# # Rescheduling the router of the mixture-of-experts loop: logits, ranking, softmax and the start of the weight broadcast run one chunk ahead, across rounds

A Trainium2 kernel in raw Bass, reviewed for correctness before it was run.

## The reference

~~~python
import numpy as np
import jax
import jax.numpy as jnp
def _softmax(x, axis=-1):
    return jax.nn.softmax(x, axis=axis)
def _gelu(x):
    return jax.nn.gelu(x, approximate=True)
def _silu(x):
    return jax.nn.silu(x)
def _sigmoid(x):
    return jax.nn.sigmoid(x)
def _layernorm(x, axis=-1, eps=1e-05):
    m = jnp.mean(x, axis=axis, keepdims=True)
    v = jnp.var(x, axis=axis, keepdims=True)
    return (x - m) / jnp.sqrt(v + eps)
def _scatter_add(tgt, idx, src, axis=0):
    return tgt.at[idx].add(src)
def _segment_sum(src, seg, n):
    return jax.ops.segment_sum(src, seg, n)
kernel_name = 'mk_adaln_d1_jaxref_r8_123a10'
def setup_inputs(seed: int=0):
    np.random.seed(seed)
    _w = jnp.asarray
    def _L0_attn_setup():
        import jax, jax.numpy as jnp
        import numpy as np
        N_HEAD = 16
        PAGE_SIZE = 32
        ROPE_THETA = 10000.0
        def _rope_tables(T, D, dtype):
            inv = 1.0 / ROPE_THETA ** (np.arange(0, D, 2, dtype=np.float32) / D)
            ang = np.outer(np.arange(T, dtype=np.float32), inv)
            return (jnp.asarray(np.cos(ang), dtype), jnp.asarray(np.sin(ang), dtype))
        def _apply_rope(x, cos, sin):
            x1 = x[..., 0::2]
            x2 = x[..., 1::2]
            c = cos[None, :, None, :]
            s = sin[None, :, None, :]
            out = jnp.stack([x1 * c - x2 * s, x1 * s + x2 * c], axis=-1)
            return out.reshape(x.shape)
        key = jax.random.key(seed)
        ks = jax.random.split(key, 6)
        B, T, E = (2, 256, 128)
        L = E // 2
        sc = lambda fan: 1.0 / np.sqrt(fan)
        return {'x': jax.random.normal(ks[0], (B, T, E), jnp.float32), 'wq': jax.random.normal(ks[1], (E, E), jnp.float32) * sc(E), 'w_down': jax.random.normal(ks[2], (E, L), jnp.float32) * sc(E), 'wk_up': jax.random.normal(ks[3], (L, E), jnp.float32) * sc(L), 'wv_up': jax.random.normal(ks[4], (L, E), jnp.float32) * sc(L), 'wo': jax.random.normal(ks[5], (E, E), jnp.float32) * sc(E)}
    _L0_attn_in = _L0_attn_setup()
    def _L0_ffn_setup():
        import jax, jax.numpy as jnp
        import numpy as np
        B, S, H, F, E, R, TOPK = (4, 256, 128, 512, 4, 4, 2)
        def _more_forward(x, Wg, bg, W1, b1, W2, b2):
            b, s, h = x.shape
            cur = x
            for r in range(R):
                flat = cur.reshape(-1, h)
                logits = flat @ Wg[r] + bg[r]
                vals, idx = jax.lax.top_k(logits, TOPK)
                w = jax.nn.softmax(vals, axis=-1)
                cw = jnp.sum(jax.nn.one_hot(idx, E, dtype=flat.dtype) * w[..., None], axis=1)
                hmid = jax.nn.gelu(jnp.einsum('nh,ehf->enf', flat, W1) + b1[:, None, :])
                y = jnp.einsum('enf,efh->enh', hmid, W2) + b2[:, None, :]
                out = jnp.einsum('ne,enh->nh', cw, y)
                cur = cur + out.reshape(b, s, h)
            return cur
        key = jax.random.key(seed)
        ks = jax.random.split(key, 8)
        scale = 0.02
        return {'x': jax.random.normal(ks[0], (B, S, H), dtype=jnp.float32), 'Wg': jax.random.normal(ks[1], (R, H, E), dtype=jnp.float32) * scale, 'bg': jnp.zeros((R, E), dtype=jnp.float32), 'W1': jax.random.normal(ks[2], (E, H, F), dtype=jnp.float32) * scale, 'b1': jnp.zeros((E, F), dtype=jnp.float32), 'W2': jax.random.normal(ks[3], (E, F, H), dtype=jnp.float32) * scale, 'b2': jnp.zeros((E, H), dtype=jnp.float32)}
    _L0_ffn_in = _L0_ffn_setup()
    _L0_c = _w((lambda *s: np.random.randn(*s).astype(np.float32) * 0.05)(2, 128))
    _L0_wmod = _w((lambda *s: np.random.randn(*s).astype(np.float32) * 0.05)(128, 6 * 128) * 128 ** (-0.5))
    _d = {'L0_attn_x': _L0_attn_in['x'], 'L0_attn_wq': _L0_attn_in['wq'], 'L0_attn_w_down': _L0_attn_in['w_down'], 'L0_attn_wk_up': _L0_attn_in['wk_up'], 'L0_attn_wv_up': _L0_attn_in['wv_up'], 'L0_attn_wo': _L0_attn_in['wo'], 'L0_ffn_Wg': _L0_ffn_in['Wg'], 'L0_ffn_bg': _L0_ffn_in['bg'], 'L0_ffn_W1': _L0_ffn_in['W1'], 'L0_ffn_b1': _L0_ffn_in['b1'], 'L0_ffn_W2': _L0_ffn_in['W2'], 'L0_ffn_b2': _L0_ffn_in['b2'], 'L0_c': _L0_c, 'L0_wmod': _L0_wmod}
    _x0 = _d['L0_attn_x']
    _d['L0_attn_x'] = jax.random.normal(jax.random.fold_in(jax.random.key(seed), 1), (2, 1024, 128), dtype=_x0.dtype)
    del _x0
    return _d
def reference(L0_attn_x, L0_attn_wq, L0_attn_w_down, L0_attn_wk_up, L0_attn_wv_up, L0_attn_wo, L0_ffn_Wg, L0_ffn_bg, L0_ffn_W1, L0_ffn_b1, L0_ffn_W2, L0_ffn_b2, L0_c, L0_wmod):
    def _L0_attn_ref(x, wq, w_down, wk_up, wv_up, wo):
        import jax, jax.numpy as jnp
        import numpy as np
        N_HEAD = 16
        PAGE_SIZE = 32
        ROPE_THETA = 10000.0
        def _rope_tables(T, D, dtype):
            inv = 1.0 / ROPE_THETA ** (np.arange(0, D, 2, dtype=np.float32) / D)
            ang = np.outer(np.arange(T, dtype=np.float32), inv)
            return (jnp.asarray(np.cos(ang), dtype), jnp.asarray(np.sin(ang), dtype))
        def _apply_rope(x, cos, sin):
            x1 = x[..., 0::2]
            x2 = x[..., 1::2]
            c = cos[None, :, None, :]
            s = sin[None, :, None, :]
            out = jnp.stack([x1 * c - x2 * s, x1 * s + x2 * c], axis=-1)
            return out.reshape(x.shape)
        B, T, E = x.shape
        H = N_HEAD
        D = E // H
        q = (x @ wq).reshape(B, T, H, D)
        lat = x @ w_down
        k = (lat @ wk_up).reshape(B, T, H, D)
        v = (lat @ wv_up).reshape(B, T, H, D)
        cos, sin = _rope_tables(T, D, x.dtype)
        q = _apply_rope(q, cos, sin)
        k = _apply_rope(k, cos, sin)
        scale = 1.0 / jnp.sqrt(jnp.asarray(D, x.dtype))
        scores = jnp.einsum('bqhd,bkhd->bhqk', q, k) * scale
        pages = jnp.arange(T) // PAGE_SIZE
        allowed = pages[None, :] <= pages[:, None]
        scores = jnp.where(allowed[None, None], scores, jnp.finfo(scores.dtype).min)
        attn = jax.nn.softmax(scores, axis=-1)
        out = jnp.einsum('bhqk,bkhd->bqhd', attn, v).reshape(B, T, E)
        return out @ wo
    def _L0_ffn_ref(x, Wg, bg, W1, b1, W2, b2):
        import jax, jax.numpy as jnp
        import numpy as np
        B, S, H, F, E, R, TOPK = (4, 256, 128, 512, 4, 4, 2)
        def _more_forward(x, Wg, bg, W1, b1, W2, b2):
            b, s, h = x.shape
            cur = x
            for r in range(R):
                flat = cur.reshape(-1, h)
                logits = flat @ Wg[r] + bg[r]
                vals, idx = jax.lax.top_k(logits, TOPK)
                w = jax.nn.softmax(vals, axis=-1)
                cw = jnp.sum(jax.nn.one_hot(idx, E, dtype=flat.dtype) * w[..., None], axis=1)
                hmid = jax.nn.gelu(jnp.einsum('nh,ehf->enf', flat, W1) + b1[:, None, :])
                y = jnp.einsum('enf,efh->enh', hmid, W2) + b2[:, None, :]
                out = jnp.einsum('ne,enh->nh', cw, y)
                cur = cur + out.reshape(b, s, h)
            return cur
        return _more_forward(x, Wg, bg, W1, b1, W2, b2)
    x = L0_attn_x
    mod = (_silu(L0_c) @ L0_wmod).reshape(L0_c.shape[0], 6, 1, -1)
    sa, ca, ga, sb, cb, gb = (mod[:, 0], mod[:, 1], mod[:, 2], mod[:, 3], mod[:, 4], mod[:, 5])
    ga = (2 * (ga >= 0) - 1) * jnp.maximum(jnp.abs(ga), 0.25)
    gb = (2 * (gb >= 0) - 1) * jnp.maximum(jnp.abs(gb), 0.25)
    h = _layernorm(x, axis=-1) * (1 + ca) + sa
    x = x + ga * _L0_attn_ref(h, L0_attn_wq, L0_attn_w_down, L0_attn_wk_up, L0_attn_wv_up, L0_attn_wo)
    h = _layernorm(x, axis=-1) * (1 + cb) + sb
    x = x + gb * _L0_ffn_ref(h, L0_ffn_Wg, L0_ffn_bg, L0_ffn_W1, L0_ffn_b1, L0_ffn_W2, L0_ffn_b2)
    return x
_drawn_inputs = setup_inputs
def setup_inputs(seed=0):
    import zlib
    import numpy as np
    out = dict(_drawn_inputs(seed))
    spreads = {'L0_ffn_bg': (0.0, 0.484), 'L0_ffn_b1': (0.0, 0.625), 'L0_ffn_b2': (0.0, 0.1)}
    factors = {}
    for name, (base, spread) in spreads.items():
        noise = np.random.default_rng([zlib.crc32(name.encode()), seed]).standard_normal(out[name].shape)
        drawn = base * np.exp(spread * noise) if base else spread * noise
        out[name] = jnp.asarray(drawn.astype(out[name].dtype))
    for name, factor in factors.items():
        out[name] = (out[name] * factor).astype(out[name].dtype)
    return out
~~~

## The kernel before

This version passed the check below.

Parts that the change does not touch are left out, as marked.

~~~python
import concourse.bass as bass
import numpy as np
from concourse import mybir
from contextlib import ExitStack
F32 = mybir.dt.float32
F32R = mybir.dt.float32r
BF16 = mybir.dt.bfloat16
ALU = mybir.AluOpType
ACT = mybir.ActivationFunctionType
AX = mybir.AxisListType
P = 128
B, T, E = 2, 1024, 128
NH, D = 16, 8
LAT = 64
NE, R, FF = 4, 4, 512
PAGE = 32
TOK = B * T
NT = TOK // P
CH = 512
NCH = TOK // CH
TPC = CH // P
JB = T // P
HG = 4
NG = NH // HG
GROUPS = B * NG
SLOTS = 3
SCALE = float(D) ** -0.5
EPS = 1e-5
Q_PIECE = [0, 0, 0, 1, 1, 2]
K_PIECE = [0, 1, 2, 0, 1, 0]
TERMS = len(Q_PIECE)
ROW_ZERO = TERMS * D
ROW_PAGE = 64
ROW_MAX = P - 3
NPAGE = T // PAGE
MASKED = -3.0e38
UNITS = [
# ... lines 38 to 47 left out
NU = len(UNITS)
FIRST_UNIT = [0, 1]
LAST_UNIT = [3, NU - 1]
BINS = [
# ... lines 52 to 62 left out
GROUP_BINS = [(h, n) for h in range(HG) for n in range(len(BINS))]
NB = len(GROUP_BINS) + 1
LEAD = 3
PARTS = [GROUP_BINS[u * (NB - 1) // NU:(u + 1) * (NB - 1) // NU] for u in range(NU)]
BEFORE = [u * (NB - 1) // NU for u in range(NU)]
class Mem:
    def __init__(self, nc, stack):
        self.nc, self.stack = nc, stack
    def sb(self, name, shape, dt=F32):
        return self.stack.enter_context(self.nc.sbuf_tensor(name, shape, dt))
    def ps(self, name, shape, dt=F32):
        return self.stack.enter_context(self.nc.psum_tensor(name, shape, dt))
    def sem(self, name):
        return self.stack.enter_context(self.nc.semaphore(name))
def adaln_block(nc, w, out):
    with ExitStack() as stack:
        m = Mem(nc, stack)
        m.w, m.out = w, out
        m.qp = nc.dram_tensor("q_pieces", (GROUPS, 3, HG * D, T), BF16).ap()
        m.kp = nc.dram_tensor("k_pieces", (GROUPS, 3, HG * D, T), BF16).ap()
        m.x = m.sb("x_sb", [P, NT, E])
        m.ident = m.sb("ident", [P, P])
        m.identb = m.sb("identb", [P, P], BF16)
        m.modc = m.sb("modc", [P, 6, B])
        m.gbd = m.sb("gb_diag", [P, B, P])
        m.wog = m.sb("wog", [P, B, E])
        m.w1_hi = m.sb("w1_hi", [P, NE, FF], F32R)
        m.w1_lo = m.sb("w1_lo", [P, NE, FF], F32R)
        m.w2_hi = m.sb("w2_hi", [P, NE * FF // P, E], F32R)
        m.w2_lo = m.sb("w2_lo", [P, NE * FF // P, E], F32R)
        m.cur = m.sb("cur", [P, NCH, CH])
        m.mv = m.sb("mv", [P, NT, 2])
        m.stats = m.sb("stats", [P, NT, 6])
        m.ve = m.sb("ve", [P, NT, 1])
        m.sd = m.sb("sd", [P, NT, 1])
        m.rstd = m.sb("rstd", [P, NT, 1])
        m.nw = m.sb("nw", [P, NT, 1])
        m.wg = m.sb("wg_sb", [P, R, NE])
        m.bg = m.sb("bg_sb", [P, R, 1, NE])
        m.b1 = m.sb("b1_sb", [P, NE, FF // P])
        m.b2 = m.sb("b2_sb", [P, NE])
        m.tri = m.sb("tri", [P, 2, NE, NE])
        with ExitStack() as upto_attention:
            ma = Mem(nc, upto_attention)
            m.v = ma.sb("v_all", [P, GROUPS, JB, HG * D])
            m.ks = [ma.sb(f"ks{s}", [P, HG, T], BF16) for s in range(SLOTS)]
            m.qs = [ma.sb(f"qs{s}", [P, HG, T], BF16) for s in range(SLOTS)]
            with ExitStack() as part:
                prep(nc, m, Mem(nc, part))
            m.ovs = ma.sb("ovs", [P, GROUPS, 2, CH])
            with ExitStack() as part:
                attention(nc, m, Mem(nc, part))
            with ExitStack() as part:
                project(nc, m, Mem(nc, part))
        with ExitStack() as part:
            ffn(nc, m, Mem(nc, part))
def rstd_steps(nc, v, link, var_ok, sqrt_ok, m):
    nc.vector.tensor_scalar(m.ve[:, :, :], m.mv[:, :, 1:2], EPS, None, ALU.add).then_inc(var_ok, 1)
    v.wait_ge(sqrt_ok, 1)
    link(nc.vector.reciprocal(m.rstd[:, :, :], m.sd[:, :, :]))
# ... lines 123 to 126 left out
def prep(nc, m, l):
# ... lines 128 to 160 left out
    with nc.Block() as block:
        @block.sync
        def _(sp):
            x_dram = w["x"].rearrange("b (t p) e -> p (b t) e", p=P)
            for c in range(NCH):
                sp.dma_start(m.x[:, TPC * c:TPC * (c + 1), :], x_dram[:, TPC * c:TPC * (c + 1), :]).then_inc(in_x[c], 16)
            sp.dma_start(cos[:, :], w["cos"]).then_inc(in_tab, 16)
            sp.dma_start(sin[:, :], w["sin"]).then_inc(in_tab, 16)
            for s in range(SLOTS):
                for rows, dst in ((w["k_rows"].bitcast(BF16), m.ks[s]), (w["q_rows"].bitcast(BF16), m.qs[s])):
                    n = rows.shape[0]
                    for h in range(HG):
                        sp.dma_start(dst[ROW_ZERO:ROW_ZERO + n, h, :], rows).then_inc(in_rows, 16)
            for b in range(B):
                sp.wait_ge(piece0, 4 * (b + 1))
                sp.wait_ge(piece1, 4 * (b + 1))
                sp.wait_ge(piece2, 4 * (b + 1))
                for side, dst in enumerate((m.qp, m.kp)):
                    for hg in range(NG):
                        sp.dma_start(dst[b * NG + hg].rearrange("c r t -> r c t"),
                                     pieces[side][32 * hg:32 * hg + 32, b, :, :]).then_inc(pieces_out, 16)
            sp.wait_ge(in_rows, 16 * SLOTS * HG * 2)
            sp.wait_ge(pieces_out, 16 * B * NG * 2)
        @block.scalar
        def _(act):
            act.dma_start(ct[:, :], w["c"]).then_inc(in_mod, 16)
            act.dma_start(wmod[:, :], w["wmod"]).then_inc(in_mod, 16)
            act.dma_start(m.ident[:, :], w["ident"]).then_inc(in_mod, 16)
            for dst, name in ((wq, "wq"), (wd, "w_down"), (wk, "wk_up"), (wv, "wv_up"), (wo, "wo")):
                act.dma_start(dst[:, :], w[name]).then_inc(in_w, 16)
            act.wait_ge(in_mod, 48)
            nc.scalar.activation(ce[:, :], ct[:, :], ACT.Exp, scale=-1.0).then_inc(exp_c, 1)
            act.wait_ge(var_ok, 1)
            nc.scalar.activation(m.sd[:, :, :], m.ve[:, :, :], ACT.Sqrt).then_inc(sqrt_ok, 1)
            act.wait_ge(mod_read, 1)
            for c in range(NCH):
                b = c // 2
                act.wait_ge(turn_ok, c + 1)
                nc.scalar.activation(m.cur[:, c, :], turned[c % 2][:, :], ACT.Identity,
                                     bias=m.modc[:, 0, b:b + 1], scale=m.modc[:, 1, b:b + 1]).then_inc(h_ok, 1)
                act.wait_ge(lat_ok, c + 1)
                nc.scalar.activation(lat[:, c % 2, :], plv[0:LAT, :], ACT.Copy).then_inc(lat_sb, 1)
                act.wait_ge(v_ok, c + 1)
                j = TPC * (c % 2)
                for hg in range(NG):
# ... lines 206 to 209 left out
                for side in range(2):
                    n = 2 * c + side + 1
                    at = slice(CH * (c % 2), CH * (c % 2) + CH)
                    act.wait_ge(rot, n)
                    nc.scalar.activation(pieces[side][:, b, 0, at], ro[side][:, :], ACT.Copy).then_inc(piece0, 1)
                    act.wait_ge(rest, n)
                    nc.scalar.activation(pieces[side][:, b, 1, at], rr[side][:, :], ACT.Copy).then_inc(piece1, 1)
        @block.gpsimd
        def _(pool):
            for n in range(2 * NCH):
# ... lines 220 to 226 left out
                nc.gpsimd.tensor_tensor(rr[side][:, :], ro[side][:, :], pieces[side][:, b, 0, at],
                                        ALU.subtract).then_inc(rest, 1)
                pool.wait_ge(piece1, n + 1)
                pool.wait_ge(rest, n + 1)
                nc.gpsimd.tensor_tensor(pieces[side][:, b, 2, at], rr[side][:, :], pieces[side][:, b, 1, at],
                                        ALU.subtract).then_inc(piece2, 1)
        @block.vector
        def _(v):
# ... lines 235 to 241 left out
            link(nc.vector.reciprocal(ce[:, :], ce[:, :]))
            nc.vector.tensor_tensor(sc[:, :], ct[:, :], ce[:, :], ALU.mult).then_inc(silu_c, 1)
            nc.vector.tensor_copy(m.identb[:, :], m.ident[:, :])
            for c in range(NCH):
# ... lines 246 to 273 left out
            for c in range(NCH):
                tab = slice(CH * (c % 2), CH * (c % 2) + CH)
                for side, (ready, pp) in enumerate(((q_ok, pq), (k_ok, pk))):
# ... lines 277 to 282 left out
                    if n >= 2:
                        v.wait_ge(piece0, n - 1)
                        v.wait_ge(rest, n - 1)
                    nc.vector.tensor_tensor(ro[side][:, :], rc[side][:, :], rs[side][:, :], ALU.add).then_inc(rot, 1)
            for g, t, s in ((ga[:, :, :], gt[:, :, :], gs[:, :, :]), (m.modc[:, 5, :], bt[:, :], bs[:, :])):
                link(nc.vector.tensor_scalar(t, g, -1.0, None, ALU.mult))
# ... lines 289 to 297 left out
        def _(pe):
# ... lines 299 to 301 left out
            for b in range(B):
                mm = nc.tensor.matmul(pmod[:, E + b * E:E + (b + 1) * E], sc[:, b:b + 1].broadcast_to([P, P]),
                                      wmod[:, 2 * E:3 * E], start=True, stop=True)
            mm.then_inc(mods, 1)
            for c in range(NCH):
                pe.wait_ge(xn_ok, c + 1)
                if c >= 2:
                    pe.wait_ge(h_ok, c - 1)
                for i in range(TPC):
                    mm = nc.tensor.transpose(turned[c % 2][:, i * P:(i + 1) * P], xn[:, TPC * c + i, :], m.ident[:, :])
                mm.then_inc(turn_ok, 1)
                pe.wait_ge(h_ok, c + 1)
                pe.wait_ge(swap_ok, 1)
                if c >= 1:
                    pe.wait_ge(v_sb, c)
                    pe.wait_ge(rot_read, 2 * c)
                nc.tensor.matmul(plv[0:LAT, :], wd[:, :], m.cur[:, c, :], start=True, stop=True).then_inc(lat_ok, 1)
                nc.tensor.matmul(pq[0][:, :], wq[:, :], m.cur[:, c, :], start=True, stop=True)
                nc.tensor.matmul(pq[1][:, :], wqs[:, :], m.cur[:, c, :], start=True, stop=True).then_inc(q_ok, 1)
                pe.wait_ge(lat_sb, c + 1)
                nc.tensor.matmul(pk[0][:, :], wk[:, :], lat[:, c % 2, :], start=True, stop=True)
                nc.tensor.matmul(pk[1][:, :], wks[:, :], lat[:, c % 2, :], start=True, stop=True).then_inc(k_ok, 1)
                for i in range(TPC):
                    mm = nc.tensor.matmul(plv[:, i * P:(i + 1) * P], lat[:, c % 2, i * P:(i + 1) * P], wv[:, :],
                                          start=True, stop=True)
                mm.then_inc(v_ok, 1)
def attention(nc, m, l):
    probs = [l.sb(f"probs{s}", [P, HG, CH]) for s in range(SLOTS)]
# ... lines 330 to 345 left out
    ST_CREDIT, EXP_CREDIT, PV_CREDIT, OV_CREDIT = 1, 2, SLOTS, 2
    CHAIN = 6
# ... lines 348 to 365 left out
    with nc.Block() as block:
        @block.sync
        def _(sp):
# ... lines 369 to 373 left out
                                 m.kp[g, K_PIECE[term]].rearrange("(h d) t -> d h t", d=D)).then_inc(qk_in[s], 16)
                    sp.dma_start(m.qs[s][rows, :, :],
                                 m.qp[g, Q_PIECE[term]].rearrange("(h d) t -> d h t", d=D)).then_inc(qk_in[s], 16)
            def max_rows(i, a):
                s = a % SLOTS
                sp.wait_ge(bin_read, NB * gnum(i, a) + NB)
                sp.dma_start(m.qs[s][ROW_MAX:ROW_MAX + 3, :, :], mrow[:, :]).then_inc(mrow_in[s], 16)
            def body(i, a):
                if exists(i, a + 2):
                    sp.wait_ge(st_done, 2 * NU * gnum(i, a) + ST_CREDIT)
                    load(i, a + 2)
                if exists(i, a + 1):
                    max_rows(i, a + 1)
            load(0, 0)
            load(0, 1)
            max_rows(0, 0)
            sp.dma_start(w1_raw[:, :, :], m.w["W1"].rearrange("e h f -> h e f")).then_inc(w_in, 16)
            sp.dma_start(w2_raw[:, :, :], m.w["W2"].rearrange("e (c f) h -> f (e c) h", f=P)).then_inc(w_in, 16)
            sp.dma_start(m.wg[:, :, :], m.w["Wg"]).then_inc(small_in, 16)
            sp.dma_start(m.bg[:, :, :, :], m.w["bg"]).then_inc(small_in, 16)
            sp.dma_start(m.b1[:, :, :], m.w["b1"]).then_inc(small_in, 16)
            sp.dma_start(m.b2[:, :], m.w["b2"]).then_inc(small_in, 16)
            sp.dma_start(m.tri[:, :, :, :], m.w["tri"]).then_inc(small_in, 16)
            all_groups(sp, body)
            sp.wait_ge(small_in, 80)
        @block.gpsimd
        def _(pool):
            def stage(i, a):
                s = a % SLOTS
                nc.gpsimd.tensor_copy(vs[s][:, :, :, 0:D],
                                      m.v[:, gnum(i, a), :, :].rearrange("p j (h d) -> p j h d", d=D)).then_inc(vs_ok, 1)
            for s in range(SLOTS):
                nc.gpsimd.memset(vs[s][:, :, :, :], 0.0).then_inc(vs_init, 1)
            pool.wait_ge(vs_init, SLOTS)
            for s in range(SLOTS):
                nc.gpsimd.memset(vs[s][:, :, :, D:D + 1], 1.0).then_inc(vs_init, 1)
            pool.wait_ge(vs_init, 2 * SLOTS)
            stage(0, 0)
            stage(0, 1)
            pool.wait_ge(w_in, 32)
            for e in range(NE):
                c = slice(e * FF // P, (e + 1) * FF // P)
                nc.gpsimd.tensor_copy(m.w1_hi[:, e, :], w1_raw[:, e, :])
# ... lines 417 to 419 left out
                nc.gpsimd.tensor_tensor(m.w2_lo[:, c, :], w2_raw[:, c, :], m.w2_hi[:, c, :],
                                        ALU.subtract).then_inc(w_lo, 1)
            def body(i, a):
                if exists(i, a + 2):
# ... lines 424 to 427 left out
        @block.scalar
        def _(act):
            def exps(i, a, u):
                n = NU * gnum(i, a) + u
                for half in range(2):
                    h = slice(2 * half, 2 * half + 2)
                    act.wait_ge(st_done, 2 * n + half + 1 + ST_CREDIT)
                    if half == 0:
                        act.wait_ge(pv_done, n + 1 - SLOTS + PV_CREDIT)
                    nc.scalar.activation(probs[u % SLOTS][:, h, :], st[:, h, :], ACT.Exp,
                                         scale=SCALE).then_inc(exp_done, 1)
            def keep_output(i, a, c):
                g = gnum(i, a)
                act.wait_ge(pv_done, NU * g + LAST_UNIT[c] + 1 + PV_CREDIT)
                nc.scalar.activation(m.ovs[:, g, c, :], ov[:, c, :], ACT.Copy).then_inc(ov_read, 1)
            def body(i, a):
# ... lines 444 to 452 left out
        def _(v):
            def read_bin(i, a, k):
# ... lines 455 to 458 left out
                nc.vector.tensor_reduce(mcol[:, h, slot:slot + step * (len(blocks) - 1) + 1:step],
                                        mx[:, k % 2, 0:len(blocks) * keys].rearrange("p (b k) -> p b k", k=keys),
                                        AX.X, ALU.max, negate=True).then_inc(bin_read, 1)
            def maxima(i, a):
                g = gnum(i, a)
                at = [CHAIN * g]
                def link(ins):
                    at[0] = at[0] + 1
                    ins.then_inc(mchain, 1)
                    v.wait_ge(mchain, at[0])
                v.wait_ge(bin_read, NB * g + NB - 1)
                nm = mcol[:, :, 0:JB]
# ... lines 471 to 497 left out
        def _(pe):
            def scores(i, a, u, half):
                s, n = a % SLOTS, NU * gnum(i, a) + u
                if u == 0 and half == 0:
                    pe.wait_ge(qk_in[s], 16 * 2 * TERMS * uses(i, a))
                    pe.wait_ge(mrow_in[s], 16 * uses(i, a))
                pe.wait_ge(exp_done, 2 * n - 1 + half + EXP_CREDIT)
                for h in (2 * half, 2 * half + 1):
                    for c, j, off, q0, nq in UNITS[u]:
                        mm = nc.tensor.matmul(st[:, h, off:off + nq], m.ks[s][:, h, j * P:(j + 1) * P],
                                              m.qs[s][:, h, c * CH + q0:c * CH + q0 + nq], start=True, stop=True)
                mm.then_inc(st_done, 1)
            def weigh(i, a, u):
                s, g = a % SLOTS, gnum(i, a)
# ... lines 512 to 517 left out
                for c, j, off, q0, nq in UNITS[u]:
                    for h in range(HG):
                        mm = nc.tensor.matmul(ov[32 * h:32 * h + 32, c, q0:q0 + nq], vs[s][:, j, h, :],
                                              probs[u % SLOTS][:, h, off:off + nq],
                                              start=(u == FIRST_UNIT[c]), stop=(u == LAST_UNIT[c]),
                                              skip_group_check=True)
                mm.then_inc(pv_done, 1)
            def fill_bin(i, a, k):
                s, n = a % SLOTS, NB * gnum(i, a) + k
# ... lines 527 to 529 left out
                if not isinstance(n, int) or n >= 2:
                    pe.wait_ge(bin_read, n if k == 0 else n - 1)
                blocks, keys, _, _ = BINS[b]
                for x, (t, k0) in enumerate(blocks):
                    mm = nc.tensor.matmul(mx[:, k % 2, x * keys:(x + 1) * keys],
                                          m.qs[s][0:ROW_MAX, h, t * P:(t + 1) * P],
                                          m.ks[s][0:ROW_MAX, h, k0:k0 + keys], start=True, stop=True)
                mm.then_inc(bin_full, 1)
            def turn_maxima(i, a):
                g = gnum(i, a)
                pe.wait_ge(mchain, CHAIN * g + CHAIN)
                pe.wait_ge(bin_read, NB * g + NB - 2)
                nc.tensor.transpose(mx[0:3 * HG * JB, (NB - 1) % 2, 0:P // 2].bitcast(BF16),
                                    mpc[:, :, :, :].rearrange("p c h t -> p (c h t)"),
                                    m.identb[:, :]).then_inc(bin_full, 1)
            def part(i, a, p, half):
                ks = range(BEFORE[p], BEFORE[p] + len(PARTS[p]))
                cut = len(PARTS[p]) // 2
# ... lines 548 to 574 left out
def project(nc, m, l):
# ... lines 576 to 587 left out
    with nc.Block() as block:
        @block.tensor
        def _(pe):
            def to_tokens(t):
# ... lines 592 to 594 left out
                for hg in range(NG):
                    mm = nc.tensor.transpose(heads[t % 2][:, hg * P:(hg + 1) * P],
                                             m.ovs[:, b * NG + hg, c, i * P:(i + 1) * P], m.ident[:, :])
                mm.then_inc(heads_ok, 1)
            def back(t):
                pe.wait_ge(att_ok, t + 1)
# ... lines 601 to 604 left out
            def wo(t):
# ... lines 606 to 608 left out
                nc.tensor.matmul(added[t % 2][:, 0:E], att_t[:, t % 2, :], m.wog[:, t // JB, :],
                                 start=True, stop=True).then_inc(add_ok, 1)
            for t in range(NT + 2):
                if t < NT:
# ... lines 613 to 617 left out
            for c in range(NCH):
# ... lines 619 to 621 left out
                for i in range(TPC):
                    mm = nc.tensor.transpose(h_t[c % 2][:, i * P:(i + 1) * P], xn[:, TPC * c + i, :], m.ident[:, :])
                mm.then_inc(ht_ok, 1)
        @block.scalar
        def _(act):
            for t in range(NT):
                act.wait_ge(turn_ok, t + 1)
                if t >= 2:
                    act.wait_ge(add_ok, t - 1)
                nc.scalar.activation(att_t[:, t % 2, :], turn[t % 2][:, 0:P], ACT.Copy).then_inc(att_sb, 1)
            act.wait_ge(var_ok, 1)
            nc.scalar.activation(m.sd[:, :, :], m.ve[:, :, :], ACT.Sqrt).then_inc(sqrt_ok, 1)
            for c in range(NCH):
                b = c // 2
                act.wait_ge(ht_ok, c + 1)
                nc.scalar.activation(m.cur[:, c, :], h_t[c % 2][:, :], ACT.Identity,
                                     bias=m.modc[:, 3, b:b + 1], scale=m.modc[:, 4, b:b + 1]).then_inc(h_ok, 1)
        @block.vector
        def _(v):
# ... lines 641 to 645 left out
            def divide(t):
# ... lines 647 to 652 left out
                nc.vector.tensor_tensor(att[:, t % 2, :, :], o[:, :, 0:D],
                                        rec[:, t % 2, :, :].broadcast_to([P, NH, D]), ALU.mult).then_inc(att_ok, 1)
            def residual(t):
                v.wait_ge(add_ok, t + 1)
                nc.vector.tensor_tensor(m.x[:, t, :], m.x[:, t, :], added[t % 2][:, 0:E], ALU.add).then_inc(x_ok, 1)
                v.wait_ge(x_ok, t + 1)
                return nc.vector.bn_stats(m.stats[:, t, :], m.x[:, t, :])
# ... lines 660 to 674 left out
def ffn(nc, m, l):
    K = NE * FF // P
    NS = NCH * K
    AHEAD, RING = 2, 4
# ... lines 679 to 682 left out
    gel_lo = [l.sb(f"gel_lo{i}", [P, CH], F32R) for i in range(RING)]
    cwb = l.sb("cwb", [P, NE, CH])
    part = l.sb("part", [P, 2, CH])
    log = l.sb("log", [P, TPC, NE])
    ge, gt = l.sb("at_least", [P, TPC, NE, NE]), l.sb("above", [P, TPC, NE, NE])
    rank, half, hdiff, dl = (l.sb(n, [P, TPC, NE]) for n in ("rank", "half", "hdiff", "dl"))
    gap, th = l.sb("gap", [P, TPC, 1]), l.sb("th", [P, TPC, 1])
    cw = l.sb("cw", [P, TPC, NE])
    hid = [l.ps(f"hid{i}", [P, CH]) for i in range(RING)]
    y = [l.ps(f"y{i}", [P, CH]) for i in range(2)]
    plog = l.ps("plog", [P, CH])
    pcw = l.ps("pcw", [P, CH])
    cur_ok, hi_ok, hid_ok, gel_ok, lo_ok, y_ok = (
        l.sem(n) for n in ("cur_ok", "hi_ok", "hid_ok", "gel_ok", "lo_ok", "y_ok"))
    log_ok, gap_ok, th_ok, cw_ok, pcw_ok, cwb_ok, part_ok, add_ok, chain = (
        l.sem(n) for n in ("log_ok", "gap_ok", "th_ok", "cw_ok", "pcw_ok", "cwb_ok", "part_ok", "addf_ok", "chain"))
    last_ok, out_ok, stored = (l.sem(n) for n in ("last_ok", "out_ok", "stored"))
    GEL_CREDIT, Y_CREDIT, PART_CREDIT, ADD_CREDIT, CWB_CREDIT = RING, RING, 2, 2, 1
    LINKS = 9
    def split_step(s):
        return s // K, s % K // (FF // P), s % (FF // P)
    def base(c):
        return max(K * c - 4, 0)
    LOGITS = {base(c): c for c in range(NCH)}
    RANKS = {base(c) + 1: c for c in range(NCH)}
    TANH = {base(c) + 3: c for c in range(NCH)}
    WEIGHTS = {base(c) + 4: c for c in range(NCH)}
    SPREAD = {base(c) + 6 + e: (c, e) for c in range(NCH) for e in range(NE)}
    KEEP = {base(c) + 8 + e: (c, e) for c in range(NCH) for e in range(NE)}
    COMBINE = {min(max(base(c) + 9 + e, K * c + 4 * e + 4), NS - 1): (c, e) for c in range(NCH) for e in range(NE)}
    with nc.Block() as block:
        @block.tensor
        def _(pe):
            def up(r, s):
                if s >= NS:
                    r, s = r + 1, s - NS
                c, e, q = split_step(s)
                if s % K == 0:
                    pe.wait_ge(cur_ok, NCH * r + c + 1)
                pe.wait_ge(gel_ok, NS * r + s - RING + 1 + GEL_CREDIT)
                f = slice(q * P, (q + 1) * P)
                h = hid[s % RING][:, :]
                nc.tensor.matmul(h, m.w1_hi[:, e, f], cur_hi[:, c, :], start=True, stop=False)
                nc.tensor.matmul(h, m.w1_hi[:, e, f], cur_lo[:, c, :], start=False, stop=False)
                nc.tensor.matmul(h, m.w1_lo[:, e, f], cur_hi[:, c, :], start=False, stop=True).then_inc(hid_ok, 1)
            def down(r, s):
                c, e, q = split_step(s)
                n = NE * (NCH * r + c) + e
                if q == 0:
                    pe.wait_ge(part_ok, n - 1 + PART_CREDIT)
                pe.wait_ge(lo_ok, NS * r + s + 1)
                o, x, first, last = y[e % 2][:, :], e * (FF // P) + q, q == 0, q == FF // P - 1
                nc.tensor.matmul(o, m.w2_hi[:, x, :], gel_hi[s % RING][:, :], start=first, stop=False)
                nc.tensor.matmul(o, m.w2_lo[:, x, :], gel_hi[s % RING][:, :], start=False, stop=False)
                nc.tensor.matmul(o, m.w2_hi[:, x, :], gel_lo[s % RING][:, :], start=False, stop=last).then_inc(y_ok, 1)
            def logits(r, c):
                pe.wait_ge(cur_ok, NCH * r + c + 1)
                for i in range(TPC):
                    mm = nc.tensor.matmul(plog[:, i * NE:(i + 1) * NE], m.cur[:, c, i * P:(i + 1) * P],
                                          m.wg[:, r, :], start=True, stop=True)
                mm.then_inc(log_ok, 1)
            def spread(r, c, e):
                n = NE * (NCH * r + c) + e
                pe.wait_ge(cw_ok, NCH * r + c + 1)
                pe.wait_ge(cwb_ok, n + CWB_CREDIT)
                for i in range(TPC):
                    mm = nc.tensor.transpose(pcw[:, i * P:(i + 1) * P], cw[:, i, e:e + 1].broadcast_to([P, P]),
                                             m.ident[:, :])
                mm.then_inc(pcw_ok, 1)
            nc.tensor.sem_inc(gel_ok, GEL_CREDIT)
            nc.tensor.sem_inc(y_ok, Y_CREDIT)
            nc.tensor.sem_inc(part_ok, PART_CREDIT)
            nc.tensor.sem_inc(add_ok, ADD_CREDIT)
            nc.tensor.sem_inc(cwb_ok, CWB_CREDIT)
            for s in range(AHEAD):
                up(0, s)
            with pe.Fori(0, R) as r:
                for s in range(NS):
                    up(r, s + AHEAD)
                    if s in LOGITS:
                        logits(r, LOGITS[s])
                    if s in SPREAD:
                        spread(r, *SPREAD[s])
                    down(r, s)
            for c in range(NCH):
                pe.wait_ge(cur_ok, NCH * R + c + 1)
                if c == 0:
                    pe.wait_ge(gel_ok, NS * R + GEL_CREDIT)
                for i in range(TPC):
                    mm = nc.tensor.matmul(hid[(c + 2) % RING][:, i * P:(i + 1) * P], m.cur[:, c, i * P:(i + 1) * P],
                                          m.gbd[:, c // 2, :], start=True, stop=True)
                mm.then_inc(last_ok, 1)
        @block.scalar
        def _(act):
            def gelu(r, s):
                c, e, q = split_step(s)
                act.wait_ge(hid_ok, NS * r + s + 1)
                act.wait_ge(y_ok, NS * r + s - RING + 1 + Y_CREDIT)
                bias = m.b1[:, e, q:q + 1]
                nc.scalar.activation(gel[s % RING][:, :], hid[s % RING][:, :], ACT.Gelu_apprx_tanh, bias=bias)
                nc.scalar.activation(gel_hi[s % RING][:, :], hid[s % RING][:, :], ACT.Gelu_apprx_tanh,
                                     bias=bias).then_inc(gel_ok, 1)
            def keep(r, c, e):
                n = NE * (NCH * r + c) + e
                act.wait_ge(pcw_ok, n + 1)
                nc.scalar.activation(cwb[:, e, :], pcw[:, :], ACT.Copy).then_inc(cwb_ok, 1)
            with act.Fori(0, R) as r:
                for s in range(NS):
                    gelu(r, s)
                    if s in TANH:
                        act.wait_ge(gap_ok, NCH * r + TANH[s] + 1)
                        nc.scalar.activation(th[:, :, :], gap[:, :, :], ACT.Tanh).then_inc(th_ok, 1)
                    if s in KEEP:
                        keep(r, *KEEP[s])
        @block.vector
        def _(v):
            def low(r, s):
                v.wait_ge(gel_ok, NS * r + s + 1 + GEL_CREDIT)
                nc.vector.tensor_tensor(gel_lo[s % RING][:, :], gel[s % RING][:, :], gel_hi[s % RING][:, :],
                                        ALU.subtract).then_inc(lo_ok, 1)
            def linker(r, c, at):
                at = [at]
                def link(ins):
                    at[0] += 1
                    ins.then_inc(chain, 1)
                    v.wait_ge(chain, LINKS * (NCH * r + c) + at[0])
                return link
            def ranks(r, c):
                link = linker(r, c, 0)
                v.wait_ge(log_ok, NCH * r + c + 1)
                link(nc.vector.tensor_tensor(log[:, :, :], plog[:, 0:TPC * NE].rearrange("p (t e) -> p t e", e=NE),
                                             m.bg[:, r, :, :].broadcast_to([P, TPC, NE]), ALU.add))
                other = log[:, :, :].rearrange("p t (e j) -> p t e j", e=1).broadcast_to([P, TPC, NE, NE])
                own = log[:, :, :].rearrange("p t (e j) -> p t e j", j=1).broadcast_to([P, TPC, NE, NE])
                nc.vector.tensor_tensor(ge[:, :, :, :], other, own, ALU.is_ge)
                link(nc.vector.tensor_tensor(gt[:, :, :, :], other, own, ALU.is_gt))
                tri = [m.tri[:, i:i + 1, :, :].broadcast_to([P, TPC, NE, NE]) for i in range(2)]
                nc.vector.tensor_tensor(ge[:, :, :, :], ge[:, :, :, :], tri[0], ALU.mult)
                link(nc.vector.tensor_tensor(gt[:, :, :, :], gt[:, :, :, :], tri[1], ALU.mult))
                link(nc.vector.tensor_tensor(ge[:, :, :, :], ge[:, :, :, :], gt[:, :, :, :], ALU.add))
                link(nc.vector.tensor_reduce(rank[:, :, :], ge[:, :, :, :], AX.X, ALU.add))
                nc.vector.tensor_scalar(half[:, :, :], rank[:, :, :], 1.5, 0.5, ALU.is_lt, ALU.mult)
                link(nc.vector.tensor_scalar(hdiff[:, :, :], rank[:, :, :], 0.5, None, ALU.is_lt))
                link(nc.vector.tensor_tensor(hdiff[:, :, :], hdiff[:, :, :], half[:, :, :], ALU.subtract))
                link(nc.vector.tensor_tensor(dl[:, :, :], hdiff[:, :, :], log[:, :, :], ALU.mult))
                nc.vector.tensor_reduce(gap[:, :, :], dl[:, :, :], AX.X, ALU.add).then_inc(gap_ok, 1)
            def weights(r, c):
                link = linker(r, c, LINKS - 1)
                v.wait_ge(th_ok, NCH * r + c + 1)
                link(nc.vector.tensor_tensor(cw[:, :, :], hdiff[:, :, :], th[:, :, :].broadcast_to([P, TPC, NE]),
                                             ALU.mult))
                nc.vector.tensor_tensor(cw[:, :, :], cw[:, :, :], half[:, :, :], ALU.add).then_inc(cw_ok, 1)
            def combine(r, c, e):
                n = NE * (NCH * r + c) + e
                v.wait_ge(y_ok, NS * r + K * c + (e + 1) * (FF // P) + Y_CREDIT)
                v.wait_ge(cwb_ok, n + 1 + CWB_CREDIT)
                v.wait_ge(add_ok, n - 1 + ADD_CREDIT)
                nc.vector.scalar_tensor_tensor(out=part[:, e % 2, :], in0=y[e % 2][:, :], scalar=m.b2[:, e:e + 1],
                                               in1=cwb[:, e, :], op0=ALU.add, op1=ALU.mult).then_inc(part_ok, 1)
            with v.Fori(0, R) as r:
                for s in range(NS):
                    low(r, s)
                    if s in RANKS:
                        ranks(r, RANKS[s])
                    if s in WEIGHTS:
                        weights(r, WEIGHTS[s])
                    if s in COMBINE:
                        combine(r, *COMBINE[s])
            for c in range(NCH):
                v.wait_ge(last_ok, c + 1)
                xs = m.x[:, TPC * c:TPC * (c + 1), :]
                nc.vector.tensor_tensor(xs, xs, hid[(c + 2) % RING][:, :].rearrange("p (t e) -> p t e", e=E),
                                        ALU.add).then_inc(out_ok, 1)
        @block.gpsimd
        def _(pool):
            def parts(c, n):
                nc.gpsimd.tensor_copy(cur_hi[:, c, :], m.cur[:, c, :]).then_inc(hi_ok, 1)
                pool.wait_ge(hi_ok, n + 1)
                nc.gpsimd.tensor_tensor(cur_lo[:, c, :], m.cur[:, c, :], cur_hi[:, c, :],
                                        ALU.subtract).then_inc(cur_ok, 1)
            for c in range(NCH):
                parts(c, c)
            with pool.Fori(0, R) as r:
                for c in range(NCH):
                    for e in range(NE):
                        n = NE * (NCH * r + c) + e
                        pool.wait_ge(part_ok, n + 1 + PART_CREDIT)
                        pool.wait_ge(add_ok, n + ADD_CREDIT)
                        nc.gpsimd.tensor_tensor(m.cur[:, c, :], m.cur[:, c, :], part[:, e % 2, :],
                                                ALU.add).then_inc(add_ok, 1)
                    pool.wait_ge(hi_ok, NCH)
                    pool.wait_ge(add_ok, n + 1 + ADD_CREDIT)
                    parts(c, NCH * (r + 1) + c)
        @block.sync
        def _(sp):
            for c in range(NCH):
                sp.wait_ge(out_ok, c + 1)
                sp.dma_start(m.out.rearrange("b (t p) e -> p (b t) e", p=P)[:, TPC * c:TPC * (c + 1), :],
                             m.x[:, TPC * c:TPC * (c + 1), :]).then_inc(stored, 16)
            sp.wait_ge(stored, 16 * NCH)
def constants():
    def bf16_bits(a):
# ... lines 885 to 903 left out
_INS = {
# ... lines 905 to 908 left out
def kernel(**inputs):
# ... lines 910 to 919 left out
    for name, a in {**given, **constants()}.items():
        arrays[f"in_{name}"] = a
        dram[name] = nc.dram_tensor(f"in_{name}", a.shape, mybir.dt.from_np(a.dtype), kind="ExternalInput").ap()
    out = nc.dram_tensor("out", (B, T, E), F32, kind="ExternalOutput").ap()
# ... lines 924 to 926 left out
~~~

## The change

The FFN loop moves the routing work of each 512-token chunk earlier, so that logits, ranks, tanh, weights and the start of their broadcast hide behind the expert matmuls of the chunk before. Chunk 0 of the next round counts as chunk `NCH` of the current one, with a prologue for the very first chunk and a repeated last row of `Wg` and `bg` to feed the overhang of the last round. The ranking chain is split into four short stages spread over several steps. GELU and the low-part subtraction run one step ahead, so each expert output is combined in the step that finishes it.

~~~diff
--- before.py
+++ after.py
@@ -96,10 +96,10 @@
         m.ve = m.sb("ve", [P, NT, 1])
         m.sd = m.sb("sd", [P, NT, 1])
         m.rstd = m.sb("rstd", [P, NT, 1])
         m.nw = m.sb("nw", [P, NT, 1])
-        m.wg = m.sb("wg_sb", [P, R, NE])
-        m.bg = m.sb("bg_sb", [P, R, 1, NE])
+        m.wg = m.sb("wg_sb", [P, R + 1, NE])
+        m.bg = m.sb("bg_sb", [P, R + 1, 1, NE])
         m.b1 = m.sb("b1_sb", [P, NE, FF // P])
         m.b2 = m.sb("b2_sb", [P, NE])
         m.tri = m.sb("tri", [P, 2, NE, NE])
         with ExitStack() as upto_attention:
@@ -388,15 +388,17 @@
             load(0, 1)
             max_rows(0, 0)
             sp.dma_start(w1_raw[:, :, :], m.w["W1"].rearrange("e h f -> h e f")).then_inc(w_in, 16)
             sp.dma_start(w2_raw[:, :, :], m.w["W2"].rearrange("e (c f) h -> f (e c) h", f=P)).then_inc(w_in, 16)
-            sp.dma_start(m.wg[:, :, :], m.w["Wg"]).then_inc(small_in, 16)
-            sp.dma_start(m.bg[:, :, :, :], m.w["bg"]).then_inc(small_in, 16)
+            sp.dma_start(m.wg[:, 0:R, :], m.w["Wg"]).then_inc(small_in, 16)
+            sp.dma_start(m.wg[:, R:R + 1, :], m.w["Wg"][:, R - 1:R, :]).then_inc(small_in, 16)
+            sp.dma_start(m.bg[:, 0:R, :, :], m.w["bg"]).then_inc(small_in, 16)
+            sp.dma_start(m.bg[:, R:R + 1, :, :], m.w["bg"][:, R - 1:R, :, :]).then_inc(small_in, 16)
             sp.dma_start(m.b1[:, :, :], m.w["b1"]).then_inc(small_in, 16)
             sp.dma_start(m.b2[:, :], m.w["b2"]).then_inc(small_in, 16)
             sp.dma_start(m.tri[:, :, :, :], m.w["tri"]).then_inc(small_in, 16)
             all_groups(sp, body)
-            sp.wait_ge(small_in, 80)
+            sp.wait_ge(small_in, 112)
         @block.gpsimd
         def _(pool):
             def stage(i, a):
                 s = a % SLOTS
@@ -697,26 +699,25 @@
     log_ok, gap_ok, th_ok, cw_ok, pcw_ok, cwb_ok, part_ok, add_ok, chain = (
         l.sem(n) for n in ("log_ok", "gap_ok", "th_ok", "cw_ok", "pcw_ok", "cwb_ok", "part_ok", "addf_ok", "chain"))
     last_ok, out_ok, stored = (l.sem(n) for n in ("last_ok", "out_ok", "stored"))
     GEL_CREDIT, Y_CREDIT, PART_CREDIT, ADD_CREDIT, CWB_CREDIT = RING, RING, 2, 2, 1
-    LINKS = 9
+    LINKS = 10
+    def wrap(r, s):
+        return (r + 1, s - NS) if s >= NS else (r, s)
     def split_step(s):
         return s // K, s % K // (FF // P), s % (FF // P)
-    def base(c):
-        return max(K * c - 4, 0)
-    LOGITS = {base(c): c for c in range(NCH)}
-    RANKS = {base(c) + 1: c for c in range(NCH)}
-    TANH = {base(c) + 3: c for c in range(NCH)}
-    WEIGHTS = {base(c) + 4: c for c in range(NCH)}
-    SPREAD = {base(c) + 6 + e: (c, e) for c in range(NCH) for e in range(NE)}
-    KEEP = {base(c) + 8 + e: (c, e) for c in range(NCH) for e in range(NE)}
-    COMBINE = {min(max(base(c) + 9 + e, K * c + 4 * e + 4), NS - 1): (c, e) for c in range(NCH) for e in range(NE)}
+    LOGITS, RANKS, TANH, WEIGHTS = [-14], [-13, -11, -10, -9], [-8], [-7]
+    SPREAD = [-6 + 3 * e for e in range(NE)]
+    KEEP = [-4 + 3 * e for e in range(NE)]
+    def due(steps, s):
+        return [(c, x) for c in range(NCH + 1) for x, at in enumerate(steps) if K * c + at == s]
+    def before(steps):
+        return [x for x, at in enumerate(steps) if at < 0]
     with nc.Block() as block:
         @block.tensor
         def _(pe):
             def up(r, s):
-                if s >= NS:
-                    r, s = r + 1, s - NS
+                r, s = wrap(r, s)
                 c, e, q = split_step(s)
                 if s % K == 0:
                     pe.wait_ge(cur_ok, NCH * r + c + 1)
                 pe.wait_ge(gel_ok, NS * r + s - RING + 1 + GEL_CREDIT)
@@ -737,10 +738,10 @@
                 nc.tensor.matmul(o, m.w2_hi[:, x, :], gel_lo[s % RING][:, :], start=False, stop=last).then_inc(y_ok, 1)
             def logits(r, c):
                 pe.wait_ge(cur_ok, NCH * r + c + 1)
                 for i in range(TPC):
-                    mm = nc.tensor.matmul(plog[:, i * NE:(i + 1) * NE], m.cur[:, c, i * P:(i + 1) * P],
-                                          m.wg[:, r, :], start=True, stop=True)
+                    mm = nc.tensor.matmul(plog[:, i * NE:(i + 1) * NE], m.cur[:, c % NCH, i * P:(i + 1) * P],
+                                          m.wg[:, r + c // NCH, :], start=True, stop=True)
                 mm.then_inc(log_ok, 1)
             def spread(r, c, e):
                 n = NE * (NCH * r + c) + e
                 pe.wait_ge(cw_ok, NCH * r + c + 1)
@@ -755,27 +756,31 @@
             nc.tensor.sem_inc(add_ok, ADD_CREDIT)
             nc.tensor.sem_inc(cwb_ok, CWB_CREDIT)
             for s in range(AHEAD):
                 up(0, s)
+            logits(0, 0)
+            for e in before(SPREAD):
+                spread(0, 0, e)
             with pe.Fori(0, R) as r:
                 for s in range(NS):
                     up(r, s + AHEAD)
-                    if s in LOGITS:
-                        logits(r, LOGITS[s])
-                    if s in SPREAD:
-                        spread(r, *SPREAD[s])
+                    for c, _ in due(LOGITS, s):
+                        logits(r, c)
+                    for c, e in due(SPREAD, s):
+                        spread(r, c, e)
                     down(r, s)
             for c in range(NCH):
                 pe.wait_ge(cur_ok, NCH * R + c + 1)
                 if c == 0:
-                    pe.wait_ge(gel_ok, NS * R + GEL_CREDIT)
+                    pe.wait_ge(gel_ok, NS * R + 1 + GEL_CREDIT)
                 for i in range(TPC):
                     mm = nc.tensor.matmul(hid[(c + 2) % RING][:, i * P:(i + 1) * P], m.cur[:, c, i * P:(i + 1) * P],
                                           m.gbd[:, c // 2, :], start=True, stop=True)
                 mm.then_inc(last_ok, 1)
         @block.scalar
         def _(act):
             def gelu(r, s):
+                r, s = wrap(r, s)
                 c, e, q = split_step(s)
                 act.wait_ge(hid_ok, NS * r + s + 1)
                 act.wait_ge(y_ok, NS * r + s - RING + 1 + Y_CREDIT)
                 bias = m.b1[:, e, q:q + 1]
@@ -785,19 +790,26 @@
             def keep(r, c, e):
                 n = NE * (NCH * r + c) + e
                 act.wait_ge(pcw_ok, n + 1)
                 nc.scalar.activation(cwb[:, e, :], pcw[:, :], ACT.Copy).then_inc(cwb_ok, 1)
+            def tanh(r, c):
+                act.wait_ge(gap_ok, NCH * r + c + 1)
+                nc.scalar.activation(th[:, :, :], gap[:, :, :], ACT.Tanh).then_inc(th_ok, 1)
+            gelu(0, 0)
+            tanh(0, 0)
+            for e in before(KEEP):
+                keep(0, 0, e)
             with act.Fori(0, R) as r:
                 for s in range(NS):
-                    gelu(r, s)
-                    if s in TANH:
-                        act.wait_ge(gap_ok, NCH * r + TANH[s] + 1)
-                        nc.scalar.activation(th[:, :, :], gap[:, :, :], ACT.Tanh).then_inc(th_ok, 1)
-                    if s in KEEP:
-                        keep(r, *KEEP[s])
+                    gelu(r, s + 1)
+                    for c, _ in due(TANH, s):
+                        tanh(r, c)
+                    for c, e in due(KEEP, s):
+                        keep(r, c, e)
         @block.vector
         def _(v):
             def low(r, s):
+                r, s = wrap(r, s)
                 v.wait_ge(gel_ok, NS * r + s + 1 + GEL_CREDIT)
                 nc.vector.tensor_tensor(gel_lo[s % RING][:, :], gel[s % RING][:, :], gel_hi[s % RING][:, :],
                                         ALU.subtract).then_inc(lo_ok, 1)
             def linker(r, c, at):
@@ -806,27 +818,31 @@
                     at[0] += 1
                     ins.then_inc(chain, 1)
                     v.wait_ge(chain, LINKS * (NCH * r + c) + at[0])
                 return link
-            def ranks(r, c):
-                link = linker(r, c, 0)
-                v.wait_ge(log_ok, NCH * r + c + 1)
-                link(nc.vector.tensor_tensor(log[:, :, :], plog[:, 0:TPC * NE].rearrange("p (t e) -> p t e", e=NE),
-                                             m.bg[:, r, :, :].broadcast_to([P, TPC, NE]), ALU.add))
-                other = log[:, :, :].rearrange("p t (e j) -> p t e j", e=1).broadcast_to([P, TPC, NE, NE])
-                own = log[:, :, :].rearrange("p t (e j) -> p t e j", j=1).broadcast_to([P, TPC, NE, NE])
-                nc.vector.tensor_tensor(ge[:, :, :, :], other, own, ALU.is_ge)
-                link(nc.vector.tensor_tensor(gt[:, :, :, :], other, own, ALU.is_gt))
-                tri = [m.tri[:, i:i + 1, :, :].broadcast_to([P, TPC, NE, NE]) for i in range(2)]
-                nc.vector.tensor_tensor(ge[:, :, :, :], ge[:, :, :, :], tri[0], ALU.mult)
-                link(nc.vector.tensor_tensor(gt[:, :, :, :], gt[:, :, :, :], tri[1], ALU.mult))
-                link(nc.vector.tensor_tensor(ge[:, :, :, :], ge[:, :, :, :], gt[:, :, :, :], ALU.add))
-                link(nc.vector.tensor_reduce(rank[:, :, :], ge[:, :, :, :], AX.X, ALU.add))
-                nc.vector.tensor_scalar(half[:, :, :], rank[:, :, :], 1.5, 0.5, ALU.is_lt, ALU.mult)
-                link(nc.vector.tensor_scalar(hdiff[:, :, :], rank[:, :, :], 0.5, None, ALU.is_lt))
-                link(nc.vector.tensor_tensor(hdiff[:, :, :], hdiff[:, :, :], half[:, :, :], ALU.subtract))
-                link(nc.vector.tensor_tensor(dl[:, :, :], hdiff[:, :, :], log[:, :, :], ALU.mult))
-                nc.vector.tensor_reduce(gap[:, :, :], dl[:, :, :], AX.X, ALU.add).then_inc(gap_ok, 1)
+            def ranks(r, c, stage):
+                link = linker(r, c, [0, 3, 5, 7][stage])
+                if stage == 0:
+                    v.wait_ge(log_ok, NCH * r + c + 1)
+                    link(nc.vector.tensor_tensor(log[:, :, :], plog[:, 0:TPC * NE].rearrange("p (t e) -> p t e", e=NE),
+                                                 m.bg[:, r + c // NCH, :, :].broadcast_to([P, TPC, NE]), ALU.add))
+                    other = log[:, :, :].rearrange("p t (e j) -> p t e j", e=1).broadcast_to([P, TPC, NE, NE])
+                    own = log[:, :, :].rearrange("p t (e j) -> p t e j", j=1).broadcast_to([P, TPC, NE, NE])
+                    link(nc.vector.tensor_tensor(ge[:, :, :, :], other, own, ALU.is_ge))
+                    link(nc.vector.tensor_tensor(gt[:, :, :, :], other, own, ALU.is_gt))
+                if stage == 1:
+                    tri = [m.tri[:, i:i + 1, :, :].broadcast_to([P, TPC, NE, NE]) for i in range(2)]
+                    nc.vector.tensor_tensor(ge[:, :, :, :], ge[:, :, :, :], tri[0], ALU.mult)
+                    link(nc.vector.tensor_tensor(gt[:, :, :, :], gt[:, :, :, :], tri[1], ALU.mult))
+                    link(nc.vector.tensor_tensor(ge[:, :, :, :], ge[:, :, :, :], gt[:, :, :, :], ALU.add))
+                if stage == 2:
+                    link(nc.vector.tensor_reduce(rank[:, :, :], ge[:, :, :, :], AX.X, ALU.add))
+                    nc.vector.tensor_scalar(half[:, :, :], rank[:, :, :], 1.5, 0.5, ALU.is_lt, ALU.mult)
+                    link(nc.vector.tensor_scalar(hdiff[:, :, :], rank[:, :, :], 0.5, None, ALU.is_lt))
+                if stage == 3:
+                    link(nc.vector.tensor_tensor(hdiff[:, :, :], hdiff[:, :, :], half[:, :, :], ALU.subtract))
+                    link(nc.vector.tensor_tensor(dl[:, :, :], hdiff[:, :, :], log[:, :, :], ALU.mult))
+                    nc.vector.tensor_reduce(gap[:, :, :], dl[:, :, :], AX.X, ALU.add).then_inc(gap_ok, 1)
             def weights(r, c):
                 link = linker(r, c, LINKS - 1)
                 v.wait_ge(th_ok, NCH * r + c + 1)
                 link(nc.vector.tensor_tensor(cw[:, :, :], hdiff[:, :, :], th[:, :, :].broadcast_to([P, TPC, NE]),
@@ -838,17 +854,21 @@
                 v.wait_ge(cwb_ok, n + 1 + CWB_CREDIT)
                 v.wait_ge(add_ok, n - 1 + ADD_CREDIT)
                 nc.vector.scalar_tensor_tensor(out=part[:, e % 2, :], in0=y[e % 2][:, :], scalar=m.b2[:, e:e + 1],
                                                in1=cwb[:, e, :], op0=ALU.add, op1=ALU.mult).then_inc(part_ok, 1)
+            low(0, 0)
+            for stage in range(len(RANKS)):
+                ranks(0, 0, stage)
+            weights(0, 0)
             with v.Fori(0, R) as r:
                 for s in range(NS):
-                    low(r, s)
-                    if s in RANKS:
-                        ranks(r, RANKS[s])
-                    if s in WEIGHTS:
-                        weights(r, WEIGHTS[s])
-                    if s in COMBINE:
-                        combine(r, *COMBINE[s])
+                    low(r, s + 1)
+                    for c, stage in due(RANKS, s):
+                        ranks(r, c, stage)
+                    for c, _ in due(WEIGHTS, s):
+                        weights(r, c)
+                    if s % (FF // P) == FF // P - 1:
+                        combine(r, *split_step(s)[:2])
             for c in range(NCH):
                 v.wait_ge(last_ok, c + 1)
                 xs = m.x[:, TPC * c:TPC * (c + 1), :]
                 nc.vector.tensor_tensor(xs, xs, hid[(c + 2) % RING][:, :].rearrange("p (t e) -> p t e", e=E),
~~~

## The check

The check is the build for the chip, then a run in the instruction-level simulator with its race detector on. The run must end, and the outputs must be finite and agree with the reference within bounds. The ways it can end:

A. it passes
B. a data race: two accesses to the same memory (SBUF, PSUM or DRAM) that nothing orders, a PSUM bank conflict among them
C. a semaphore race: a wait that different increments can meet, or an increment or clear that is not ordered with a wait and can change what the wait sees
D. deadlock or hang: instructions wait on each other for ever, whether the build finds the cycle, the simulator stops, or the run times out
E. NaN or inf turns up in an output or on the way
F. wrong values: finite, but they differ from the reference by more than the check allows
G. a read of memory that was never written or still holds another tile's data, or an access out of bounds
H. the build refuses the kernel: no space, an operand or instruction that the hardware rules do not allow, or a check of the builder such as low-precision accumulation
I. the chip stops the program with an error

## The review, before the run

Numbers: NCH=4, K=16, NS=64, RING=4. PE step s runs `up(s+2)`, routing, `down(s)`. ScalarE runs `gelu(s+1)`, and VectorE runs `low(s+1)`, routing, then a combine when s%4==3.

**Schedule coverage.** `due` places logits at 2, 18, 34, 50 (c=1..4). Rank stages start at 3, 5, 6, 7, tanh at 8 and weights at 9, each plus 16 per chunk. Spreads e=2,3 of c=0 fall at 0 and 3. Spreads e=0,1 of c=4 fall at 58 and 61, and their keeps at 60 and 63. `before` gives [0, 1], so n runs without gap or repeat: 0, 1 in the prologue, then 16 per round.

**Chain counts.** The stages link 3, 2, 2 and 2 times, matching offsets `[0, 3, 5, 7]`. The weights start at `LINKS - 1` = 9 and link once. That totals 10, equal to `LINKS`.

**Deadlock.**
- `down(s)` needs `low(s)`, from VectorE step s-1.
- `low(s+1)` needs `gelu(s+1)`, which needs `up(s+1)` (PE step s-1) and `down(s-3)`.
- The combine at s needs `down(s)`, whose `low` was issued a step before.
- `spread(c,0)` at Kc-6 needs weights at Kc-7, tanh at Kc-8 and logits at Kc-14. Later spreads need the keep one step earlier.
- In the prologue, logits, ranks, tanh, weights, spread 0, keep 0 and spread 1 resolve in order; credits are issued first. No cycle exists.

**`cwb` reuse, the place that deserves the least trust.** No wait names the old combine directly.
- The tightest case is `keep(c,3)` at ScalarE step Kc+5. It follows `gelu(Kc+6)`, whose `y_ok` wait means `down(Kc+2)` finished, hence `low(Kc+2)` at VectorE step Kc+1. The old `combine(c-1,3)` ran at Kc-1, so it is ordered.
- For e=2, the keep at Kc+2 implies `low(Kc-1)` at VectorE step Kc-2, after the combine at Kc-5.
- e=0 and e=1 have more margin.
- The old version relied on the same kind of chain.

**Other reuse.**
- `cw`: `weights(c+1)` at Kc+9 waits `th_ok`. That tanh follows `keep(c,3)`, which waited for the last spread of c.
- `plog`: `logits(c+1)` follows `spread(c,0)`, which waited `cw_ok(c)` and so the ranks read.
- `gap`, `th`: VectorE waits `th_ok` before rewriting `gap`. Tanh waits for the `gap_ok` issued after the old weights.
- `pcw`: `cwb_ok >= n+1` means keep n-1 is done.
- `y`, `part`, `hid`, `gel`: their credit waits are unchanged and hold with the shift. `gelu(s)` follows `down(s-4)`.
- `m.cur`: early logits wait `cur_ok >= NCH*r+c+1`. GpSimd cannot change that chunk until its combine, which follows its ranks.

**Last round.**
- `logits(3,4)` waits `cur_ok >= 17`, the update of chunk 0 at about step 15, and reads row 4 of `wg`; its ranks read row 4 of `bg`; both are loaded.
- `up(4,0)` and `up(4,1)` bring `hid_ok` to 258. `gelu(4,0)` needs 257 and `y_ok` 257 of a final 260.
- `low(4,0)` needs `gel_ok` 261, equal to 4+257. The tail waits for the same 261 before it rewrites the `hid` banks, so the extra read of `hid[0]` is covered. `hid[1]` holds an unread result that PE itself overwrites.

**Same-engine reads.** `ge` and `gt` of stage 0 are both linked. The unlinked `ge` multiply and `half` precede a linked instruction on the in-order VectorE, as in the passing version.

**Loads and shapes.** Seven small DMAs of 16 give 112, matching the wait. Destinations are disjoint. The slices follow the ranks the old copies implied, though the host layout of `bg` is not shown. `wg` and `bg` together grow by 32 bytes per partition, and the eight PSUM banks are unchanged.

**Numerics.** Routing arithmetic and operand precision are unchanged. The overhang uses finite weights and its results are discarded.

Chances: A 0.88, B 0.04, C 0.01, D 0.02, E 0.005, F 0.02, G 0.005, H 0.015, I 0.005.

Forecast: A

## The result

The version passed the check.

## Which parts matter

Each of these was run through the same check:

- the change without its part at lines 100 to 393 (from `m.wg = m.sb("wg_sb", [P, R, NE])`) of the kernel before: was refused by the build ("IndexError: For AP AP { tensor: Py(0x7fa59f96b740), offset: Int(0), ap: BoxedI64Pairs([[16, 128], [4, 4], [1, 4]]), const_val: None, runtime_checks: RuntimeChecks(None), dep_tracking_offset: None }, index RuntimeValue(val=BinaryOp(left=RuntimeValue(val=RegisterHandles(handles=(RegisterHandle(name="PE_PE___fori_4240_i_snap_4243", engine=PE),)), min_val=0, max_val=3, guaranteed_mod_val=0, out_of_modulus=1), right=RuntimeValue(val=1, min_val=1, max_val=1, guaranteed_mod_val=0, out_of_modulus=1), op=add), min_val=1, max_val=4, guaranteed_mod_val=0, out_of_mo")
- the change without its part at lines 717 to 759 (from `if s >= NS:`) of the kernel before: was refused by the build ("IndexError: index 4 for dimension 1 is out of range [0, 4) for [128, 4, 512]. Note bass does not support negative indexing. /   line 118, in adaln_block: ffn(nc, m, Mem(nc, part)) /   line 716, in ffn: @block.tensor")

## Why

The version passed, and the code shows an order for each risky place. The counts use NCH=4, K=16, NS=64 and RING=4. At step s PE runs `up(s+2)`, routing and `down(s)`, ScalarE starts with `gelu(s+1)`, and VectorE starts with `low(s+1)`.

**Indices past the last chunk.** The two runs with a part left out decide this place.
- `due` counts chunks up to NCH, so `logits` is called with c=4. With the old `m.cur[:, c, ...]` the build refused index 4 on a `[128, 4, 512]` tensor, so `c % NCH` is needed.
- With only R rows the build refused the index r+1, whose maximum is 4, on a four-row AP. The fifth row of `wg` is needed, and `bg` is indexed the same way.
- Both refusals came before any simulation. They say nothing about the copies into row R, the wait at 112 or the prologue.

**Counters.**
- Stages link 3+2+2+2 times from offsets `[0, 3, 5, 7]`, and `weights` adds one, which makes `LINKS = 10`. Chunk 4 of round r gives the base 10·(4r+4), which chunk 0 of round r+1 would have.
- The prologue supplies chunk 0 and spreads 0 and 1. Round r then continues from n=16r+2, with no gap or repeat.
- Leaving `LINKS` at 9 would have put the `weights` wait of the first chunk one count too low and the chain waits of later chunks too low as well, so they could pass before their own increments (not run).

**Progress.**
- `spread(c, 0)` sits at PE step Kc-6 and waits for `weights` at VectorE step Kc-7. Before `weights`, VectorE must pass `low(Kc-6)`, fed by `gelu(Kc-6)` and by `up(Kc-6)` at PE step Kc-8. PE has already issued that `up`.
- With the first spread at Kc-9, the code order on PE would be spread, then `up(Kc-6)`. PE would wait for `cw_ok` while the `up` that VectorE needs stood behind it, which is a deadlock (not run). The margin is two steps.

**Reuse of `cwb`.**
- `keep(c, 3)` at ScalarE step Kc+5 follows `gelu(Kc+6)`. Its `y_ok` wait means `down(Kc+2)` is done, hence `low(Kc+2)` at VectorE step Kc+1. The old `combine(c-1, 3)` was issued at Kc-1.
- No semaphore names that combine directly. The order rests on engines that finish in program order.

**Reuse of `cw`.** `weights(c+1)` at Kc+9 waits for `th_ok`. That tanh, at ScalarE step Kc+8, follows `keep(c, 3)`, which waited for the last spread of chunk c.

**The end of the last round.**
- ScalarE now also runs `gelu(4, 0)`, which reads `hid[0]`. The tail on PE rewrites `hid[0]` at c=2.
- The changed line `pe.wait_ge(gel_ok, NS * R + 1 + GEL_CREDIT)` asks for 261, which only that GELU supplies.
- At the old 260, `down(63)` and `cur_ok` at 19 would not imply that the read was over, so it would be unordered with the tail's write (not run).
- The overhang logits read row R of `wg`, and the overhang ranks read row R of `bg`. Without the two copies they would read memory that nothing wrote (not run).

**Not settled.** No run removed the prologue, the `+ 1`, the row R loads or the new `LINKS` alone. Those explanations rest on counting. Nothing shown says whether the kernel became faster.

## On a chip

The check shows order and values in the simulator, not speed, so whether the earlier routing really hides behind the matmuls is open; nothing shown measures it. The chains that protect `cwb` and the `hid` banks rest on in-order completion. The Trainium skill's PSUM page states that matmuls complete in program order; for ScalarE and VectorE it states that the queues are strict FIFO, which is less than a statement about completion. The same page says that a PE write and a ScalarE read in one bank and quadrant at the same time raise a collision error, so the 261 wait matters there too.

## The review in hindsight

The forecast was right. The deciding step was to look for an order where no semaphore names the earlier reader. For `cwb` it went from `keep(c,3)` through the `y_ok` wait of `gelu(Kc+6)` to `low(Kc+2)` and so past `combine(c-1,3)`. It also counted the overhang with real values: `gel_ok` 261 for both `low(4,0)` and the tail, and `y_ok` 257 of 260.

There is one small gap. The deadlock section says that the combine at s needs `down(s)`, but does not place another of its waits, `cwb_ok`, in the step order. It closes easily: `keep(c,e)` sits at Kc-4+3e and `combine(c,e)` at Kc+3+4e. The section also lists the waits without saying how far the schedule is from a cycle, which is two steps for the first spread.

## What to carry to other kernels

When a loop is rescheduled so that work for the next trip runs in this one, check the index of the overhang in every tensor it touches: here two runs with such a part left out were refused by the build over exactly that. Then recount each semaphore over prologue, loop and overhang, and check which waits after the loop must rise by what the overhang adds. Where a buffer is rewritten without a wait that names its last reader, trace a chain of waits on engines that complete in order. The Trainium skill's PSUM page states completion in program order for matmuls, and strict FIFO queues for ScalarE and VectorE, so where the chain needs completion order on those two a wait that names the reader is the stronger choice.
